# A change to a kernel

A Trainium2 kernel in raw Bass. Each change is traced through the code before it is run; then its result is given, and at the end why.

## The inputs

From the reference program:

~~~python
kernel_name = 'mk_adaln_attn_ffn_d1_seqx_r8_a2a8ef'
~~~

The reference program's inputs, by name, type and shape:

~~~text
x: float32 [64, 32, 512]
itok_B_0_15: int32 [64]
itok_B_2_6: int32 [64]
L0_cond_weights: float32 [16, 32, 32]
L0_attn_qkv_w: float32 [12288, 512]
L0_attn_out_w: float32 [512, 4096]
L0_attn_gate_w: float32 [4096, 512]
L0_attn_norm_w: float32 [4096]
L0_cond2_W_gate: float32 [1376, 512]
L0_cond2_W_up: float32 [1376, 512]
L0_cond2_W_down: float32 [512, 1376]
L0_cond2_A_gate: float32 [1, 16, 16, 512]
L0_cond2_B_gate: float32 [1, 16, 1376, 16]
L0_cond2_A_up: float32 [1, 16, 16, 512]
L0_cond2_B_up: float32 [1, 16, 1376, 16]
L0_cond2_A_down: float32 [1, 16, 16, 1376]
L0_cond2_B_down: float32 [1, 16, 512, 16]
L0_ffn_weight_real: float32 [512, 512]
L0_ffn_bias: float32 [512]
~~~

## The kernel

This version passes the check below. Parts that the changes do not touch are left out, as marked.

~~~python
from contextlib import ExitStack
import numpy as np
import concourse.bass as bass
from concourse import mybir
F32 = mybir.dt.float32
F32R = mybir.dt.float32r
I32 = mybir.dt.int32
U32 = mybir.dt.uint32
ALU = mybir.AluOpType
ACT = mybir.ActivationFunctionType
P = 128
BATCH, SEQ, HID = 64, 32, 512
TOK = BATCH * SEQ
KH = HID // P
NT = 512
NC = TOK // NT
TILES = TOK // P
TPC = NT // P
HEADS, D = 32, 128
CONDS, RANK = 16, 16
F = 1376
FC = -(-F // P)
EPS = 1e-5
HD = HEADS * D
FUNITS = FC * NC
GB = P // RANK
GT = GB * SEQ
NG = TOK // GT
GPC = NT // GT
FW_AT = [0, HID, 2 * HID, 3 * HID]
FP = len(FW_AT) - 1
HALF = TOK // 2
CPH = NC // 2
QUADS = HEADS // 4
SETS = 8 * QUADS
NSETS = 2 * SETS
P1, P5, P6, P2, P7, P3, P4 = range(7)
PLACE = [0, 1, 3, 2, 4, 5, 6]
ROLE = "bcbabcb"
G01, V0, V1, Q0, Q1, G23, Q2, Q3 = range(8)
GROUPS = [slice(0, 2), slice(2, 4), slice(4, 7)]
GROUP_OF = [0, 0, 1, 1, 2, 2, 2]
GROUP_END = [P5, P2, P4]
LEFT = [[(1, 0, "aa"), (1, 1, "bb"), (1, 2, "cc"), (2, 0, "de"), (2, 1, "ee")],
        [(1, 2, "aa")],
        [(1, 0, "cc"), (1, 1, "ee")],
        [(0, 2, "__"), (1, 0, "aa"), (1, 1, "bb"), (1, 2, "cc")]
        ] + 4 * [[(1, 0, "aa"), (1, 1, "bb"), (1, 2, "dd")]]
MIXED = [(c, k) for c in range(2) for k in range(4)]
UNITS = HEADS * NC
PAIRS = 2 * HEADS // 2
UPH = UNITS // 2
def wait(eng, sem, value):
    if not isinstance(value, int) or value > 0:
        eng.wait_ge(sem, value)
def ck(c):
    return slice(c * NT, (c + 1) * NT)
def col(n, w=P):
    return slice(n * w, (n + 1) * w)
def gathered(t):
    return t if t < TILES // 2 else TILES // 2 + t // TPC - CPH
def left_count(w):
    return w - 1
def sum_count(n):
    return n - 1
def released_by(w):
    return w - w % 8 + 2 if w % 8 in (1, 2) else w
def head_at(n):
    pos = n % 8
    if pos in (Q1, G23):
        return 4 * (n // 8) + pos - Q1
    if pos == Q3:
        return 4 * (n // 8) + 2
    if pos == G01 and n % SETS:
        return 4 * (n // 8) - 1
    return None
def outs_at(n):
    pos = n % 8
    if pos == Q2 or (pos == Q3 and (n + 1) % SETS):
        return 2 * (n // 8), pos - Q2
    if pos in (V0, V1) and n % SETS >= 8:
        return 2 * (n // 8) - 1, pos - V0
    if n == SETS + V0:
        return PAIRS // 2 - 1, 1
    return None
def outs_from(n):
    return P2 if n % 8 == V0 else P1
def qk_set(h):
    return 8 * (h // 4) + [Q0, Q1, Q2, Q3][h % 4]
def gate_set(h):
    return 8 * (h // 4) + (G01 if h % 4 < 2 else G23)
def build(nc, x_tok, x_t, cond_idx, rank_idx, consts, eye, cond_w, set_w, out_w, misc, a_w,
          ffn_w, b_w, bdown_w, lin_n, lin_t, bias, h_spill, x1_spill, out):
    with ExitStack() as ctx:
        def sem(name):
            return ctx.enter_context(nc.semaphore(name))
        def sb(name, shape, dt=F32, scope=ctx):
            return scope.enter_context(nc.sbuf_tensor(name, shape, dt))
        banks = [ctx.enter_context(nc.psum_tensor(f"bank{n}", [P, NT], F32)) for n in range(8)]
        bank_s, bank_o, bank_x0, bank_x1 = banks[4:]
        bank_out = [bank_x0, bank_x1]
        bank_q, bank_k, bank_g, bank_v = banks[:4]
        bank_f = [bank_s, bank_o, bank_x0, bank_x1]
        bank_bd = [bank_v, bank_q, bank_k]
        def bank_of(n, role):
            return banks[{"a": 2 - n % 2, "b": 3 * (n % 2), "c": 1 + n % 2}[role]]
# ... lines 107 to 119 left out
        t_hi = sb("t_hi", [P, 7, 2, NT], F32R, att)
# ... lines 121 to 212 left out
        def in_half(c):
            return ck(c % CPH)
        def acc_at(c, k=slice(None)):
            return accs[c // CPH][:, k, in_half(c)]
        def hx_hi_at(c, k=slice(None)):
            return hx_hi[c // CPH][:, k, in_half(c)]
        def hx_lo_at(c, k=slice(None)):
            return hx_lo[c // CPH][:, k, in_half(c)]
        ld_small, ld_late = sem("ld_small"), sem("ld_late")
        ld_gath = [sem(f"ld_gath{t}") for t in range(TILES // 2)] + [sem("ld_gath_c2"), sem("ld_gath_c3")]
# ... lines 223 to 232 left out
        t_sum, t_hi_done, t_lo_done = sem("t_sum"), sem("t_hi_done"), sem("t_lo_done")
# ... lines 234 to 261 left out
        def result_at(n, i):
            pos, r, c = n % 8, [0, 1, 0, 1][i], [0, 1, 1, 0][i]
            if pos in (V0, V1):
                at = TPC * c + 2 * (pos - V0)
                return vt[:, at:at + 2, col(r, 2 * D)]
            if pos in (G01, G23):
                return tg[:, int(pos == G23), r, c, :]
            return qk[:, r, c, :]
        def at_banks(g):
            return banks[0:2] if g < 4 else banks[4:6] if g == 4 else banks[6:8]
        def rank_bank(g):
            return banks[[2, 6, 2, 6, 4, 5, 4, 5][g]]
        def ag_at(g):
            if g < 4:
                return ag[:, g, :]
            return [ag_late[:, :], ag_more[:, 0, HALF:TOK], ag_more[:, 1, HALF:TOK], ag_late[:, :]][g - 4]
        def three(pe, dst, w_h, w_l, x_h, x_l, first, last, open_bank=False):
            pe.matmul(dst, w_h, x_h, start=first, stop=False, skip_group_check=open_bank)
            pe.matmul(dst, w_h, x_l, start=False, stop=False, skip_group_check=open_bank)
            return pe.matmul(dst, w_l, x_h, start=False, stop=last, skip_group_check=open_bank)
        block = ctx.enter_context(nc.Block())
        @block.sync
        def _(sp):
            def load_x(half, at):
                sp.dma_start(x_tiles[:, 4 * at:4 * at + 4, :], x_tok[:, 8 * half + 4 * at:8 * half + 4 * at + 4, :]
                             ).then_inc(ld_x[2 * half + at], 16)
            def load_raw(w):
                if w >= 3:
                    sp.wait_ge(s_lo_done, 3 * left_count(w - 2) + 3)
                sp.dma_start(raw[:, w % 2, 0:7:2, :], set_w[w % SETS]).then_inc(ld_raw[w % 2], 16)
            def load_wo(pair):
                if pair > 0:
                    sp.wait_ge(wo_lo_done, 2 * pair)
                sp.dma_start(raw_o[:, :, :], out_w[pair % 16]).then_inc(ld_wo, 16)
            def load_misc(pair):
                if pair >= 2:
                    sp.wait_ge(masked, 4 * (pair - 1))
                    sp.wait_ge(wo_lo_done, 2 * (pair - 1))
                sp.dma_start(mb[:, pair % 2], misc[pair % 16]).then_inc(ld_m[pair % 2], 16)
            sp.dma_start(cidx[:, :], cond_idx).then_inc(ld_small, 16)
            sp.dma_start(const[:, :], consts).then_inc(ld_small, 16)
            load_x(0, 0)
            sp.wait_ge(ld_gath[0], 16)
            load_x(0, 1)
            sp.dma_start(raw_first, set_w[0]).then_inc(ld_first, 16)
            sp.wait_ge(ld_gath[2 * TPC - 2], 16)
            load_raw(1)
            load_raw(2)
            sp.dma_start(ridx[:, :], rank_idx).then_inc(ld_late, 16)
            sp.dma_start(bias_sb[:, :], bias).then_inc(ld_late, 16)
            sp.dma_start(ident[:, :], eye).then_inc(ld_late, 16)
            load_misc(0)
            load_misc(1)
            sp.wait_ge(mix_done, 2 * KH)
            load_x(1, 0)
            load_x(1, 1)
            load_raw(3)
            sp.wait_ge(p_done, 7)
            load_wo(0)
            load_raw(4)
            load_raw(5)
            sp.wait_ge(mix_out, 3 * KH)
            for b in range(4):
# ... lines 325 to 384 left out
        def _(pool):
            def gather_mixing(c):
                for t in range(c * TPC, (c + 1) * TPC):
                    pool.indirect_dma_start(gath[:, t, :], None, cond_w,
                                            bass.IndirectOffsetOnAxis(ap=gidx[:, t:t + 1], axis=0)
                                            ).then_inc(ld_gath[gathered(t)], 16)
            def sums(w):
                r = raw[:, w % 2]
                a11, s1, a12, s2, a21, s4, a22 = (r[:, i, :] for i in range(7))
                done = 4 * left_count(w)
                pool.wait_ge(ld_raw[w % 2], 16 * ((w + 1) // 2))
                pool.tensor_tensor(s1, a21, a22, ALU.add).then_inc(s_sum, 1)
                pool.wait_ge(s_sum, done + 1)
                pool.tensor_tensor(a21, a11, a21, ALU.subtract).then_inc(s_sum, 1)
                pool.tensor_tensor(s2, s1, a11, ALU.subtract).then_inc(s_sum, 1)
                pool.wait_ge(s_sum, done + 3)
                pool.tensor_tensor(s4, a12, s2, ALU.subtract).then_inc(s_sum, 1)
            def add_square(u):
                at = sq_acc[:, ck(u % CPH)]
                pool.wait_ge(sq_done, u + 1)
                if u % UPH < CPH:
                    if u >= UPH:
                        pool.wait_ge(nrm_done, CPH * 2)
                    pool.tensor_copy(at, sq[:, u % 2, :]).then_inc(sq_added, 1)
                else:
                    pool.wait_ge(sq_added, u - 1)
                    pool.tensor_tensor(at, at, sq[:, u % 2, :], ALU.add).then_inc(sq_added, 1)
# ... lines 412 to 430 left out
            def gather_a(g):
                if g == NG - 1:
                    pool.wait_ge(at_done, 5)
                pool.indirect_dma_start(ag_at(g), None, a_w,
                                        bass.IndirectOffsetOnAxis(ap=aidx[:, g:g + 1], axis=0)
                                        ).then_inc(ld_ag[g], 16)
            def gather_lora(slot, par, c):
                for g in range(GPC):
                    n = GPC * c + g
                    pool.indirect_dma_start(lraw[:, slot, g, :], None, b_w,
                                            bass.IndirectOffsetOnAxis(ap=fidx[:, par, n:n + 1], axis=0)
                                            ).then_inc(ld_lw[slot], 16)
            def gather_bdown(c):
                for g in range(GPC):
                    n = GPC * c + g
                    pool.indirect_dma_start(bdg[c % 3][:, g, :], None, bdown_w,
                                            bass.IndirectOffsetOnAxis(ap=aidx[:, n:n + 1], axis=0)
                                            ).then_inc(ld_bd[c % 3], 16)
            def split_x1(c):
                pool.wait_ge(x1_hi, c + 1)
                if c >= CPH:
                    pool.wait_ge(at_done, 4)
                for k in range(KH):
                    pool.tensor_tensor(hx_lo_at(c, k), acc_at(c, k), hx_hi_at(c, k).bitcast(F32),
                                       ALU.subtract).then_inc(x1_lo, 1)
            def clear(c):
                pool.wait_ge(x1_lo, KH * (c + 1))
                pool.wait_ge(rank_done, GPC * (c + 1))
                pool.memset(acc_at(c), 0.0).then_inc(facc_zero, 1)
# ... lines 460 to 480 left out
            def next_lora(m, j):
                u, c, par, f = 8 * m + j, j % 4, j // 4 % 2, 2 * m + j // 4
                pool.wait_ge(lbl_done, u - 1)
                pool.wait_ge(la_done, u - 1)
                if c == 0 and not (isinstance(f, int) and f < 2):
                    pool.tensor_tensor(fidx[:, par, :], fidx[:, par, :], fstep[:, :], ALU.add
                                       ).then_inc(fidx_done, 1)
                    pool.wait_ge(fidx_done, f)
                pool.sem_inc(fidx_seen, 1)
                gather_lora(j % 2, par, c)
# ... lines 491 to 519 left out
        def _(pe):
            def mix_tile(t):
                pe.wait_ge(ld_x[t // TPC], 16)
                pe.wait_ge(mixw_done, 2 * t + 2)
                pe.wait_ge(mixw_more, 2 * t + 2)
                for k in range(KH):
                    mm = pe.matmul(banks[(KH * (t // TPC) + k + 4) % 8][:, col(t % TPC)], x_tiles[:, t, col(k)],
                                   mixw[:, t, :], start=True, stop=True)
                    if t % TPC == TPC - 1:
                        mm.then_inc(mix_done, 1)
            def mix(i, dst):
                c, k = MIXED[i % 8][0] + CPH * (i // 8), MIXED[i % 8][1]
                pe.wait_ge(ld_x[c], 16)
                pe.wait_ge(mixw_done, TILES + 4 * (c - CPH + 1))
                if i == 8:
                    pe.wait_ge(formed, 4)
                for t in range(TPC):
                    mm = pe.matmul(dst[:, col(t)], x_tiles[:, (c % CPH) * TPC + t, col(k)],
                                   mixw[:, c * TPC + t, :], start=True, stop=True)
                mm.then_inc(mix_done, 1)
# ... lines 540 to 575 left out
            def first_sums(i, r, c, signals):
                pe.wait_ge(ld_first, 16)
                pe.wait_ge(mix_out, KH)
                if c:
                    pe.wait_ge(mix_late, KH)
                for half in range(2):
                    for k in range(2):
                        mm = pe.matmul(banks[4 + i][:, :], raw_first[:, 2 * r + half, col(k)],
                                       mixed_at[2 * c + half][:, k, :], start=(half + k == 0),
                                       stop=(half + k == 2))
                mm.then_inc(p_done, signals)
            def score(h, c):
                u = 2 * h + c
                pe.wait_ge(formed, 4 * qk_set(h) + 4)
                wait(pe, masked, u)
                if u == UPH:
                    pe.wait_ge(ms_done, 1)
                for t in range(TPC):
                    for b in range(P // SEQ):
                        at = slice(t * P + b * SEQ, t * P + (b + 1) * SEQ)
                        mm = pe.matmul(bank_s[b * SEQ:(b + 1) * SEQ, col(t, SEQ)], qk[:, 1, c, at],
                                       qk[:, 0, c, at], start=True, stop=True)
                mm.then_inc(s_done, 1)
            def attend(h, c):
                u = 2 * h + c
                pe.wait_ge(masked, u + 1)
                pe.wait_ge(formed, 4 * (h // 4 * 8 + V1) + 4)
                wait(pe, t1_done, u)
                wait(pe, sq_done, u)
                if u == UPH:
                    pe.wait_ge(ms_done, 2)
                for t in range(TPC):
                    mm = pe.matmul(bank_o[:, col(t)], vt[:, TPC * c + t, col(h % 4)], sm[:, c, col(t)],
                                   start=True, stop=True)
                mm.then_inc(o_done, 1)
            def project_out(pair, c, n):
                g = (2 * pair + c) * KH + n
                pe.wait_ge(go_done, 4 * pair + 2 + c + 1)
                pe.wait_ge(wo_lo_done, 2 * pair + 2)
                wait(pe, out_acc, g - 1)
                if g < 2:
                    pe.wait_ge(mix_out, 3 * KH)
                for i in range(2):
                    mm = three(pe, bank_out[g % 2][:, :], wo_hi[:, i, col(n)], wo_lo[:, i, col(n)],
                               go_hi[:, i, c, :], go_lo[:, i, c, :], i == 0, i == 1)
                mm.then_inc(out_done, 1)
            def sum_squares(c, dst):
                pe.wait_ge(sq_added, UPH * (c // CPH + 1) - 1 + c % CPH)
                pe.wait_ge(ones_set, 1)
                if c % CPH == 0:
                    pe.wait_ge(masked, UPH * (c // CPH + 1))
                else:
                    pe.wait_ge(t1_done, UPH * (c // CPH + 1))
                pe.matmul(dst[:, :], ones[:, :], sq_acc[:, ck(c % CPH)], start=True, stop=True
                          ).then_inc(ss_done, 1)
            def after(n, j):
                h, outs = head_at(n), outs_at(n)
                if h is not None and j == P5:
                    score(h, 0)
                if outs and 0 <= j - outs_from(n) < KH:
                    project_out(*outs, j - outs_from(n))
                if n in (V1, Q0) and j < KH:
                    i = 8 + KH * (n - V1) + j
                    pe.wait_ge(mix_out, max(i - 1 - KH, KH))
                    pe.wait_ge(mix_late, KH)
                    mix(i, bank_out[i % 2])
                if h is not None and j == P2:
                    score(h, 1)
                    attend(h, 0)
                if h is not None and j == P4:
                    attend(h, 1)
            def tail(half):
                last = HEADS * (half + 1) - 1
                pair = last // 2
                n = SETS * (half + 1)
                project_out(pair - 1, 1, 0)
                project_out(pair - 1, 1, 1)
                score(last, 0)
                project_out(pair - 1, 1, 2)
                score(last, 1)
                project_out(pair - 1, 1, 3)
                attend(last, 0)
                if half == 0:
                    product(n, P1)
                else:
                    transpose_a(0)
                attend(last, 1)
                if half == 0:
                    product(n, P5)
                for k in range(KH):
                    project_out(pair, 0, k)
                if half == 1:
                    transpose_a(1)
# ... lines 669 to 671 left out
                if half == 1:
                    for k in range(KH):
                        project_out(pair, 1, k)
                sum_squares(2 * half + 1, bank_o)
                if half == 1:
# ... lines 677 to 684 left out
            def transpose_la(u, slot, chunk_loads):
                pe.wait_ge(ld_lw[slot], 16 * GPC * chunk_loads)
                wait(pe, lal_done, u)
                for g in range(GPC):
                    mm = pe.transpose(bank_v[:, col(g)], lraw[:, slot, g, col(2)], ident[:, :])
                mm.then_inc(la_done, 1)
            def transpose_a(g):
                if g == 0:
                    pe.wait_ge(formed, 4 * NSETS)
                    pe.wait_ge(ld_late, 48)
                pe.wait_ge(ld_ag[g], 16)
                wait(pe, at_copied, 2 * g)
                for m in range(2):
                    for k in range(KH):
                        mm = pe.transpose(at_banks(g)[m][:, col(k)], ag_at(g)[:, col(KH * m + k)], ident[:, :])
                mm.then_inc(at_done, 1)
# ... lines 701 to 742 left out
            def down_ranks(u, j):
                pe.wait_ge(fal_done, u + 1)
                pe.wait_ge(lal_done, u + 1)
                wait(pe, td_acc, u)
                for g in range(GPC):
                    mm = three(pe, bank_g[:, col(g, GT)], la_hi[:, j % 2, col(g)], la_lo[:, j % 2, col(g)],
                               fa_hi[:, col(g, GT)], fa_lo[:, col(g, GT)], True, True)
                mm.then_inc(td_done, 1)
# ... lines 751 to 753 left out
                def downs():
                    for n in range(KH):
                        g = KH * (u - 1) + n
                        if n == 0 and (u - 1) % 4 == 0:
                            pe.wait_ge(fl_done, FP * bf + FP)
                        if isinstance(u, int) and u == 1 and n == 0:
                            pe.wait_ge(at_copied, 10)
                        wait(pe, f_acc, g - 3)
                        at = slice(FW_AT[2] + n * P, FW_AT[2] + (n + 1) * P)
                        three(pe, bank_f[n][:, :], fw_hi[bpar][:, at], fw_lo[bpar][:, at],
                              fa_hi[:, :], fa_lo[:, :], True, True).then_inc(fo_done, 1)
# ... lines 765 to 811 left out
            def linear(c):
                pe.wait_ge(yl_done if c else yl0_done, KH * max(c, 1))
                for o in range(KH):
                    n = KH * c + o
                    if n >= 4:
                        pe.wait_ge(res_act, n - 3)
                    for k in range(KH):
                        pe.matmul(banks[4 + n % 4][:, :], sgn[:, k, col(o)], y_hi[:, c % 2, k, :],
                                  start=(k == 0), stop=False)
                        mm = pe.matmul(banks[4 + n % 4][:, :], sgn[:, k, col(o)], y_lo[:, c % 2, k, :],
                                       start=False, stop=(k == KH - 1))
                    mm.then_inc(lin_done, 1)
# ... lines 824 to 829 left out
        def _(act):
            def mix_copy(i, src, dst):
                act.wait_ge(mix_done, i + 1)
                act.activation(dst, src[:, :], ACT.Copy).then_inc(mix_out, 1)
            def right_hi(half, j):
                if j in (P1, P2, P3):
                    if half:
                        act.wait_ge(ld_h[int(j != P1)], 32)
                    elif j == P3:
                        act.wait_ge(mix_late, KH)
                    else:
                        act.wait_ge(mix_out, {P1: 2, P2: 4}[j])
                else:
                    act.wait_ge(t_sum, 4 * half + {P5: 1, P6: 2, P7: 3, P4: 4}[j])
                if half:
                    act.wait_ge(p_done, 7 * (SETS - 1) + j + 1)
                act.activation(t_hi[:, j], t_from[j][half], ACT.Copy).then_inc(t_hi_done, 1)
            def left_hi(w, g):
                act.wait_ge(s_sum, 4 * left_count(w) + [1, 3, 4][g])
                if w >= 3:
                    act.wait_ge(p_done, 7 * released_by(w - 2) + GROUP_END[g] + 1)
                act.activation(s_hi[:, w % 2, GROUPS[g], :], raw[:, w % 2, GROUPS[g], :], ACT.Copy
                               ).then_inc(s_hi_done, 1)
            def out_hi(pair):
                act.wait_ge(ld_wo, 16 * pair + 16)
                wait(act, out_done, 2 * KH * pair)
                if pair == 0:
                    act.wait_ge(mix_done, 4 * KH)
                act.wait_ge(ld_m[pair % 2], 16 * (pair // 2) + 16)
                for i in range(2):
                    act.activation(wo_hi[:, i, :], raw_o[:, i, :], ACT.Copy,
                                   scale=mb[:, pair % 2, i, P:P + 1]).then_inc(wo_hi_done, 1)
            def snap_copy(n, i):
                act.wait_ge(p_done, 7 * n + i + 1)
                if n >= 2:
                    act.wait_ge(joined, 3 * sum_count(n - 1) + i + 1)
                act.activation(snap[:, i, :], bank_of(n, "bcb"[i])[:, :], ACT.Copy).then_inc(snapped, 1)
            def form(n, i):
# ... lines 868 to 873 left out
                else:
                    act.wait_ge(p_done, 7 * n + 7)
                    src = bank_of(n, "b")[:, :]
                    if pos in (V0, V1):
                        src = src.rearrange("p (t f) -> p t f", t=2)
                act.activation(dst, src, func, scale=scale).then_inc(formed, 1)
            def square(u):
                act.wait_ge(o_done, u + 1)
                wait(act, sq_added, u - 1)
                act.activation(sq[:, u % 2, :], bank_o[:, :], ACT.Square).then_inc(sq_done, 1)
            def gate_hi(u):
                h, c = u // 2, u % 2
                pair = h // 2
                act.wait_ge(t1_done, u + 1)
                if pair > 0:
                    act.wait_ge(out_done, KH * (2 * (pair - 1) + c + 1))
                else:
                    act.wait_ge(h_stored, 64)
                if pair == PAIRS // 2:
                    act.wait_ge(x1_done, 2)
                act.activation(go_hi[:, h % 2, c, :], t1[:, :], ACT.Copy).then_inc(goh_done, 1)
            def form_first(i):
                at = result_at(0, [0, 3, 2, 1][i])
                act.wait_ge(p_done, [1, 2, 3, 7][i])
                act.activation(at, banks[4 + i][:, :], ACT.Tanh, scale=0.5).then_inc(formed, 1)
            def mixing_more(t):
                act.wait_ge(mixw_zero, 1)
                act.wait_ge(ld_gath[t], 16)
                for b in range(2, 4):
                    rows = slice(SEQ * b, SEQ * (b + 1))
                    act.activation(mixw[rows, t, rows], gath[rows, t, :], ACT.Copy).then_inc(mixw_more, 1)
            def root(half):
                act.wait_ge(rec_done, 2 * half + 2)
                act.activation(sq_acc[:, :], sq_acc[:, :], ACT.Sqrt).then_inc(rstd_done, 1)
            def prepare(n, slot):
                for w, g, at in LEFT[n % 8]:
                    if at[0] == slot and 2 < n + w < NSETS:
                        left_hi(n + w, g)
            def mixed_out(n, i):
                if n in (V1, Q0):
                    i += 8 + KH * (n - V1)
                    mix_copy(i, bank_out[i % 2], hst[:, i - 8, :])
            def first_set():
                def mixed(i):
                    mix_copy(i, banks[(i + 4) % 8], mixed_at[i // 2][:, i % 2, :])
                act.wait_ge(warm, 1)
                act.activation(alpha[:, :], alpha[:, :], ACT.Silu)
                for t in range(TPC + 2):
                    mixing_more(t)
                mixed(0)
                mixing_more(TPC + 2)
                mixing_more(TPC + 3)
                mixed(1)
                mixed(2)
                mixed(3)
                right_hi(0, P1)
                left_hi(1, 0)
                right_hi(0, P5)
                left_hi(1, 1)
                left_hi(1, 2)
                left_hi(2, 0)
                right_hi(0, P6)
                left_hi(2, 1)
                right_hi(0, P2)
                form_first(0)
                right_hi(0, P7)
                left_hi(2, 2)
                right_hi(0, P3)
                right_hi(0, P4)
                for i in range(1, 4):
                    form_first(i)
            def one_set(n):
                h, before = head_at(n), head_at(n - 1) if n % SETS else None
                if before is not None:
                    square(2 * before + 1)
                prepare(n, "_")
                if n != SETS:
                    snap_copy(n, 0)
                    if before is not None:
                        gate_hi(2 * before + 1)
                    mixed_out(n, 0)
                    prepare(n, "a")
                    if n == SETS - 1:
                        right_hi(1, P1)
                    snap_copy(n, 1)
                else:
                    for j in (P6, P2, P7, P3):
                        right_hi(1, j)
                    prepare(n, "a")
                    prepare(n, "b")
                mixed_out(n, 1)
                if n != SETS:
                    prepare(n, "b")
                if n % 8 == G01 and n % SETS:
                    out_hi(n // 8 * 2 - 1)
                snap_copy(n, 2)
                if n == SETS:
                    right_hi(1, P4)
                mixed_out(n, 2)
                prepare(n, "c")
                prepare(n, "d")
                if n % 8 == Q0 and n > Q0:
                    out_hi(n // 8 * 2)
                if n == SETS + Q0:
                    root(0)
                form(n, 0)
                mixed_out(n, 3)
                if h is not None:
                    square(2 * h)
                    gate_hi(2 * h)
                form(n, 1)
                prepare(n, "e")
                form(n, 2)
                form(n, 3)
                if n == SETS - 1:
                    right_hi(1, P5)
                if n == Q0:
                    out_hi(0)
            def tail(half):
# ... lines 993 to 999 left out
                if half == 0:
                    snap_copy(n, 0)
                square(2 * last + 1)
                if half == 0:
                    snap_copy(n, 1)
                gate_hi(2 * last + 1)
            def x1_his(c):
                if c < CPH:
                    act.wait_ge(ld_acc0, 16 * CPH)
                else:
                    act.wait_ge(x1_done, 2 * c + 2)
                act.activation(hx_hi_at(c), acc_at(c), ACT.Copy).then_inc(x1_hi, 1)
            def copy_at(g):
                act.wait_ge(at_done, g + 1)
                if g < 2:
                    act.wait_ge(go_done, UNITS)
                else:
                    act.wait_ge(rank_done, g - 1)
                for m in range(2):
                    act.activation(agt[:, g % 2, col(m, HID)], at_banks(g)[m][:, :], ACT.Copy
                                   ).then_inc(at_copied, 1)
# ... lines 1021 to 1025 left out
            def ffn_hi(f, p, par):
                act.wait_ge(ld_f[p], 16 * f + 16)
                at = slice(FW_AT[p], FW_AT[p + 1])
                act.activation(fw_hi[par][:, at], fraw[:, at], ACT.Copy).then_inc(fh_done, 1)
            def ranks_hi(c):
                act.wait_ge(rank_masked, GPC * (c + 1))
                if c == 2:
                    act.wait_ge(at_done, 7)
                act.activation(rk_hi[:, :, ck(c)], rk[:, :, ck(c)], ACT.Copy).then_inc(rk_hi_done, 1)
            def lora_hi(u, slot, slot_loads):
                act.wait_ge(ld_lw[slot], 16 * GPC * slot_loads)
                act.activation(lb_hi[:, slot, :, :], lraw[:, slot, :, 0:2 * P], ACT.Copy).then_inc(lbh_done, 1)
                act.wait_ge(la_done, u + 1)
                act.activation(la_hi[:, slot, :], bank_v[:, 0:GPC * P], ACT.Copy).then_inc(lah_done, 1)
# ... lines 1040 to 1089 left out
            def y_his(c):
                for o in range(KH):
                    n = KH * c + o
                    act.wait_ge(y_done, n + 1)
                    if c >= 2 and o == 0:
                        act.wait_ge(lin_done, KH * (c - 1))
                    act.activation(y_hi[:, c % 2, o, :], acc_at(c, o), ACT.Copy).then_inc(yh_done, 1)
# ... lines 1097 to 1110 left out
        def _(dve):
# ... lines 1112 to 1116 left out
            def mixing_tile(t):
                dve.wait_ge(ld_gath[t], 16)
                for b in range(2):
                    rows = slice(SEQ * b, SEQ * (b + 1))
                    dve.tensor_copy(mixw[rows, t, rows], gath[rows, t, :]).then_inc(mixw_done, 1)
            def mixing_weights(c):
                ts = slice(c * TPC, (c + 1) * TPC)
                dve.wait_ge(ld_gath[gathered(c * TPC)], 16 * TPC)
                for b in range(P // SEQ):
                    rows = slice(SEQ * b, SEQ * (b + 1))
                    dve.tensor_copy(mixw[rows, ts, rows], gath[rows, ts, :]).then_inc(mixw_done, 1)
            def right_lo(half, j):
                dve.wait_ge(t_hi_done, 7 * half + j + 1)
                dve.tensor_tensor(t_lo[:, j], t_from[j][half], t_hi[:, j].bitcast(F32), ALU.subtract
                                  ).then_inc(t_lo_done, 1)
            def right_sum(half, i):
                dst, a, b = [(h_t1, h_b12, h_b11), (h_t2, h_b22, h_t1), (h_t3, h_b22, h_b12),
                             (h_t4, h_b21, h_t2)][i]
                if half:
                    dve.wait_ge(ld_h[0 if i == 0 else 1], 32)
                    dve.wait_ge(t_lo_done, 7 + [P1, P5, P1, P6][i] + 1)
                else:
                    dve.wait_ge(mix_out, 2 if i == 0 else KH)
                    dve.wait_ge(mix_late, 2 if i == 0 else KH)
                wait(dve, t_sum, 4 * half + i)
                dve.tensor_tensor(dst[half], a[half], b[half], ALU.subtract).then_inc(t_sum, 1)
            def left_lo(w, g):
                dve.wait_ge(s_hi_done, 3 * left_count(w) + g + 1)
                dve.tensor_tensor(s_lo[:, w % 2, GROUPS[g], :], raw[:, w % 2, GROUPS[g], :],
                                  s_hi[:, w % 2, GROUPS[g], :].bitcast(F32), ALU.subtract
                                  ).then_inc(s_lo_done, 1)
            def out_lo(pair):
                for i in range(2):
                    dve.wait_ge(wo_hi_done, 2 * pair + i + 1)
                    dve.scalar_tensor_tensor(out=wo_lo[:, i, :], in0=raw_o[:, i, :],
                                             scalar=mb[:, pair % 2, i, P:P + 1],
                                             in1=wo_hi[:, i, :].bitcast(F32), op0=ALU.mult,
                                             op1=ALU.subtract).then_inc(wo_lo_done, 1)
            def join(n, i):
                j, role, part = [(P2, "a", 0), (P7, "b", 1), (P3, "c", 2)][i]
                pos = n % 8
                dst, src, add = result_at(n, i), bank_of(n, role)[:, :], snap[:, part, :]
                if pos in (V0, V1):
                    src, add = (a.rearrange("p (t f) -> p t f", t=2) for a in (src, add))
                dve.wait_ge(p_done, 7 * n + j + 1)
                dve.wait_ge(snapped, 3 * sum_count(n) + part + 1)
                if i == 0 and n in (1, SETS):
                    dve.wait_ge(t_lo_done, 7 * (n // SETS) + 7)
                if i == 0 and pos == V0:
                    wait(dve, o_done, n - V0)
                if i == 1 and head_at(n) is not None:
                    dve.wait_ge(s_done, 2 * head_at(n) + 2)
                dve.tensor_tensor(dst, src, add, ALU.add).then_inc(joined, 1)
            def mask(u):
                h, c = u // 2, u % 2
                m = mb[:, h // 2 % 2, h % 2, 0:P]
                dve.wait_ge(s_done, u + 1)
                dve.wait_ge(ld_m[h // 2 % 2], 16 * (h // 4) + 16)
                wait(dve, o_done, u - 1)
                dve.tensor_tensor(sm[:, c, :].rearrange("p (t b n) -> p t b n", t=TPC, n=SEQ),
                                  bank_s[:, 0:P].rearrange("p (t n) -> p t n", t=TPC).unsqueeze(2)
                                  .to_broadcast([P, TPC, P // SEQ, SEQ]),
                                  m.rearrange("p (b n) -> p b n", n=SEQ).unsqueeze(1)
                                  .to_broadcast([P, TPC, P // SEQ, SEQ]),
                                  ALU.mult).then_inc(masked, 1)
            def gate_value(u):
                h, c = u // 2, u % 2
                dve.wait_ge(sq_done, u + 1)
                dve.wait_ge(formed, 4 * gate_set(h) + 4)
                wait(dve, go_done, u)
                dve.scalar_tensor_tensor(out=t1[:, :], in0=tg[:, h // 2 % 2, h % 2, c, :], scalar=1.0,
                                         in1=bank_o[:, :], op0=ALU.add, op1=ALU.mult).then_inc(t1_done, 1)
            def gate_lo(u):
                h, c = u // 2, u % 2
                dve.wait_ge(goh_done, u + 1)
                if h // 2 == PAIRS // 2:
                    dve.wait_ge(x1_done, 2 * CPH)
                dve.tensor_tensor(go_lo[:, h % 2, c, :], t1[:, :], go_hi[:, h % 2, c, :].bitcast(F32),
                                  ALU.subtract).then_inc(go_done, 1)
            def add_out(pair, c, n):
                g = (2 * pair + c) * KH + n
                at = acc1[:, n, ck(c)]
                dve.wait_ge(out_done, g + 1)
                if pair % (PAIRS // 2) == 0:
                    if pair:
                        dve.wait_ge(x1_stored, 16 * CPH)
                    dve.tensor_copy(at, bank_out[g % 2][:, :]).then_inc(out_acc, 1)
                else:
                    dve.tensor_tensor(at, at, bank_out[g % 2][:, :], ALU.add).then_inc(out_acc, 1)
            def mean(c, src):
                at = sq_acc[:, ck(c % CPH)]
                dve.wait_ge(ss_done, c + 1)
                dve.tensor_scalar(at, src[:, :], 4.0 / HD, EPS, ALU.mult, ALU.add).then_inc(ms_done, 1)
                dve.wait_ge(ms_done, c + 1)
                dve.reciprocal(at, at).then_inc(rec_done, 1)
            def scale_o(c, i):
                at = acc1[:, 2 * i:2 * i + 2, in_half(c)]
                dve.wait_ge(rstd_done, c // CPH + 1)
                dve.wait_ge(out_acc, KH * PAIRS * (c // CPH + 1))
                dve.tensor_tensor(at, at, sq_acc[:, in_half(c)].unsqueeze(1).to_broadcast([P, 2, NT]),
                                  ALU.mult).then_inc(nrm_done, 1)
            def add_x(c, i):
                at = acc1[:, 2 * i:2 * i + 2, in_half(c)]
                if c < CPH:
                    x = xst[:, c, :].rearrange("p (k n) -> p k n", k=KH)[:, 2 * i:2 * i + 2, :]
                else:
                    x = xst1[:, 2 * i:2 * i + 2, in_half(c)]
                dve.wait_ge(nrm_done, 2 * c + i + 1)
                dve.wait_ge(ld_xt[c], 16)
                dve.tensor_tensor(at, at, x, ALU.add).then_inc(x1_done, 1)
            def prepare(n, slot):
                for w, g, at in LEFT[n % 8]:
                    if at[1] == slot and 2 < n + w < NSETS:
                        left_lo(n + w, g)
            def added(n, after):
                if outs_at(n) and 0 <= after - outs_from(n) < KH:
                    add_out(*outs_at(n), after - outs_from(n))
            def first_set():
                for i in range(KH, 2 * KH):
                    dve.wait_ge(mix_done, i + 1)
                    dve.tensor_copy(mixed_at[i // 2][:, i % 2, :], banks[(i + 4) % 8][:, :]).then_inc(mix_late, 1)
                    if i == KH + 1:
                        right_sum(0, 0)
                right_lo(0, P1)
                left_lo(1, 0)
                right_lo(0, P5)
                left_lo(1, 1)
                left_lo(1, 2)
                left_lo(2, 0)
                right_sum(0, 1)
                right_lo(0, P6)
                left_lo(2, 1)
                right_lo(0, P2)
                right_sum(0, 2)
                right_lo(0, P7)
                left_lo(2, 2)
                right_sum(0, 3)
                right_lo(0, P3)
                right_lo(0, P4)
            def rank_rows():
                dve.wait_ge(ld_late, 48)
                dve.tensor_scalar(aidx[:, :], ridx[:, :], float(RANK), const[:, 1:2], ALU.mult, ALU.add
                                  ).then_inc(ridx_done, 1)
                dve.wait_ge(ridx_done, 1)
                for par in range(2):
                    dve.tensor_scalar(fidx[:, par, :], aidx[:, :], float(par * CONDS * RANK), None, ALU.add
                                      ).then_inc(ridx_done, 1)
            def one_set(n):
                h, before = head_at(n), head_at(n - 1) if n % SETS else None
                if n == SETS:
                    pair = PAIRS // 2 - 1
                    add_out(pair, 0, 0)
                    right_sum(1, 1)
                    add_out(pair, 0, 1)
                    add_out(pair, 0, 2)
                    right_lo(1, P6)
                    right_sum(1, 2)
                    add_out(pair, 0, 3)
                    right_lo(1, P2)
                    right_sum(1, 3)
                    right_lo(1, P7)
                    right_lo(1, P3)
                    prepare(n, "a")
                    prepare(n, "b")
                    right_lo(1, P4)
                    join(n, 0)
                    join(n, 1)
                    prepare(n, "c")
                    prepare(n, "e")
                    join(n, 2)
                    return
                if before is not None:
                    gate_value(2 * before + 1)
                prepare(n, "_")
                added(n, P1)
                if h is not None:
                    mask(2 * h)
                if before is not None:
                    gate_lo(2 * before + 1)
                prepare(n, "a")
                if n == SETS + V0:
                    mean(0, bank_s)
                if n == SETS + Q1:
                    scale_o(1, 0)
                added(n, P5)
                prepare(n, "b")
                if n == SETS + Q1:
                    add_x(0, 0)
                    add_x(0, 1)
                if n % 8 == V0 and n % SETS > 8:
                    out_lo(n // 8 * 2 - 1)
                added(n, P6)
                prepare(n, "c")
                join(n, 0)
                if h is not None:
                    mask(2 * h + 1)
                added(n, P2)
                prepare(n, "d")
                if n % 8 == G01:
                    join(n, 1)
                if h is not None:
                    gate_value(2 * h)
                if n % 8 != G01:
                    join(n, 1)
                if n in (V0, V1):
                    mixing_weights(CPH + n - V0)
                added(n, P7)
                if n == SETS - 1:
                    right_lo(1, P1)
                if h is not None and n != SETS + Q1:
                    gate_lo(2 * h)
                prepare(n, "e")
                join(n, 2)
                if n == SETS - 1:
                    right_sum(1, 0)
                added(n, P3)
                added(n, P4)
                if n == Q0:
                    out_lo(0)
                    rank_rows()
                if n % 8 == Q0 and n > Q0:
                    out_lo(n // 8 * 2)
                if n == SETS + V0:
                    mean(1, bank_o)
                if n == SETS + Q0:
                    scale_o(0, 0)
                    scale_o(0, 1)
                if n == SETS + Q1:
                    scale_o(1, 1)
                    add_x(1, 0)
                    add_x(1, 1)
                    gate_lo(2 * h)
            def tail(half):
                last = HEADS * (half + 1) - 1
                pair = last // 2
                gate_value(2 * last - 1)
                add_out(pair - 1, 1, 0)
                if half == 0:
                    right_lo(1, P5)
                mask(2 * last)
                add_out(pair - 1, 1, 1)
                mask(2 * last + 1)
                add_out(pair - 1, 1, 2)
                add_out(pair - 1, 1, 3)
                gate_lo(2 * last - 1)
                gate_value(2 * last)
# ... lines 1363 to 1374 left out
            def mask_ranks(g):
                dve.wait_ge(rank_done, g + 1)
                dve.tensor_tensor(rk[:, :, col(g, GT)].rearrange("p m (b s) -> p m b s", s=SEQ),
                                  rank_bank(g)[:, :].rearrange("p (m b s) -> p m b s", m=2, s=SEQ),
                                  const[:, 2:2 + GB].unsqueeze(1).unsqueeze(3).to_broadcast([P, 2, GB, SEQ]),
                                  ALU.mult).then_inc(rank_masked, 1)
            def norm(c):
                for i in range(2):
                    scale_o(c, i)
                for i in range(2):
                    add_x(c, i)
            def ranks_lo(c):
                dve.wait_ge(rk_hi_done, c + 1)
                dve.tensor_tensor(rk_lo[:, :, ck(c)], rk[:, :, ck(c)], rk_hi[:, :, ck(c)].bitcast(F32),
                                  ALU.subtract).then_inc(rk_lo_done, 1)
            def lora_lo(u, slot):
                dve.wait_ge(lbh_done, u + 1)
                dve.tensor_tensor(lb_lo[:, slot, :, :], lraw[:, slot, :, 0:2 * P],
                                  lb_hi[:, slot, :, :].bitcast(F32), ALU.subtract).then_inc(lbl_done, 1)
                dve.wait_ge(lah_done, u + 1)
                dve.tensor_tensor(la_lo[:, slot, :], bank_v[:, 0:GPC * P],
                                  la_hi[:, slot, :].bitcast(F32), ALU.subtract).then_inc(lal_done, 1)
            def ffn_lo(f, p, par):
                dve.wait_ge(fh_done, FP * f + p + 1)
                at = slice(FW_AT[p], FW_AT[p + 1])
                dve.tensor_tensor(fw_lo[par][:, at], fraw[:, at], fw_hi[par][:, at].bitcast(F32),
                                  ALU.subtract).then_inc(fl_done, 1)
            def add_down(u, c, n):
                dve.wait_ge(fo_done, KH * u + n + 1)
                dve.tensor_tensor(acc_at(c, n), acc_at(c, n), bank_f[n][:, :], ALU.add).then_inc(f_acc, 1)
            def add_td(u, c):
                dve.wait_ge(td_done, u + 1)
                dve.tensor_tensor(td[:, ck(c)], td[:, ck(c)], bank_g[:, :], ALU.add).then_inc(td_acc, 1)
# ... lines 1408 to 1457 left out
            def mask_td(c):
                dve.wait_ge(td_acc, FUNITS - NC + c + 1)
                at = td[:, ck(c)].rearrange("p (g b s) -> p g b s", g=GPC, s=SEQ)
                half = const[:, 2:2 + GB].unsqueeze(1).unsqueeze(3).to_broadcast([P, GPC, GB, SEQ])
                dve.tensor_tensor(at, at, half, ALU.mult).then_inc(td_masked, 1)
            def add_bdown(c):
                for o in range(KH):
                    n = KH * c + o
                    dve.wait_ge(bd_done, n + 1)
                    dve.tensor_tensor(acc_at(c, o), acc_at(c, o), bank_bd[n % 3][:, :], ALU.add
                                      ).then_inc(y_done, 1)
# ... lines 1469 to 1479 left out
            def y_los(c):
                for o in range(KH):
                    n = KH * c + o
                    dve.wait_ge(yh_done, n + 1)
                    dve.tensor_tensor(y_lo[:, c % 2, o, :], acc_at(c, o),
                                      y_hi[:, c % 2, o, :].bitcast(F32), ALU.subtract).then_inc(yl_done, 1)
# ... lines 1486 to 1497 left out
def decay_masks():
    layer, layers = 1, 32
    base = np.float32(1.0 / 2.0 ** (8.0 / HEADS))
    factor = np.float32(1.0 - layer / (layers - 1 + 1e-05) + 1e-05)
    slope = base ** (np.arange(HEADS, dtype=np.float32) + 1) * factor
    diff = np.arange(SEQ)[None, :] - np.arange(SEQ)[:, None]
    one = np.where(diff >= 0, np.exp(-slope[:, None, None] * np.maximum(diff, 0)), 0.0) * 0.5
    full = np.zeros((HEADS, P, P), np.float32)
    for b in range(P // SEQ):
        full[:, b * SEQ:(b + 1) * SEQ, b * SEQ:(b + 1) * SEQ] = one
    return full
def kernel(**inputs):
# ... lines 1510 to 1514 left out
    def chunked(w):
        return np.asarray(w).reshape(-1, KH, P).transpose(2, 1, 0)
    def blocks(top, bottom):
        halves = [w.reshape(-1, 2, 2, P).transpose(1, 3, 2, 0) for w in (top, bottom)]
        return np.stack([halves[0][0], halves[0][1], halves[1][0], halves[1][1]], 1)
# ... lines 1520 to 1534 left out
    def padded(w, axis):
        shape = list(w.shape)
        shape[axis] = FC * P - F
        return np.concatenate([w, np.zeros(shape, w.dtype)], axis)
    def hidden(w):
        return padded(np.asarray(w), 0).reshape(FC, P, KH, P).transpose(0, 3, 2, 1).reshape(FC, P, HID)
# ... lines 1541 to 1543 left out
    def ranks(w):
        w = padded(np.asarray(w)[0], 1).transpose(0, 2, 1).reshape(CONDS * RANK, FC, P)
        return w.transpose(1, 0, 2).reshape(FC * CONDS * RANK, P)
# ... lines 1547 to 1569 left out
    args = {n: nc.dram_tensor(n + "_dram", a.shape, mybir.dt.from_np(a.dtype), kind="ExternalInput").ap()
            for n, a in arrays.items()}
    out = nc.dram_tensor("out_dram", (KH, P, TOK), F32, kind="ExternalOutput").ap()
    h_spill = nc.dram_tensor("h_spill_dram", (4, P, 2, NT), F32, kind="Internal").ap()
    x1_spill = nc.dram_tensor("x1_spill_dram", (CPH, P, KH, NT), F32, kind="Internal").ap()
# ... lines 1575 to 1579 left out
~~~

## The check

Each version is built for the chip and then run in the instruction-level simulator with its race detector on. The run must end, and the outputs must be finite and agree with the reference within bounds. A version can fail by a data race, a semaphore race, a deadlock, NaN or inf, wrong values, a read of memory that it has not written, or a refusal by the build. The simulator fills memory that was never written with NaN and refuses most reads of bytes that still belong to an earlier tile.

## Change 1, to the kernel above

~~~diff
--- before.py
+++ after.py
@@ -41,8 +41,8 @@
 GROUPS = [slice(0, 2), slice(2, 4), slice(4, 7)]
 GROUP_OF = [0, 0, 1, 1, 2, 2, 2]
 GROUP_END = [P5, P2, P4]
-LEFT = [[(1, 0, "aa"), (1, 1, "bb"), (1, 2, "cc"), (2, 0, "de"), (2, 1, "ee")],
-        [(1, 2, "aa")],
+LEFT = [[(1, 0, "aa"), (1, 1, "bb"), (1, 2, "cc"), (2, 0, "de")],
+        [(1, 1, "__"), (1, 2, "aa")],
         [(1, 0, "cc"), (1, 1, "ee")],
         [(0, 2, "__"), (1, 0, "aa"), (1, 1, "bb"), (1, 2, "cc")]
         ] + 4 * [[(1, 0, "aa"), (1, 1, "bb"), (1, 2, "dd")]]
@@ -83,8 +83,9 @@
     if n == SETS + V0:
         return PAIRS // 2 - 1, 1
     return None
-def outs_from(n):
-    return P2 if n % 8 == V0 else P1
+def pieces(n, j):
+    first, second = (P7, P4) if n % 8 == V0 else (P6, P7)
+    return {first: (0, 1), second: (2, 3)}.get(j, ()) if outs_at(n) else ()
 def qk_set(h):
     return 8 * (h // 4) + [Q0, Q1, Q2, Q3][h % 4]
 def gate_set(h):
@@ -303,6 +304,7 @@
             load_x(0, 0)
             sp.wait_ge(ld_gath[0], 16)
             load_x(0, 1)
+            sp.wait_ge(ld_gath[TPC], 16)
             sp.dma_start(raw_first, set_w[0]).then_inc(ld_first, 16)
             sp.wait_ge(ld_gath[2 * TPC - 2], 16)
             load_raw(1)
@@ -632,8 +634,8 @@
                 h, outs = head_at(n), outs_at(n)
                 if h is not None and j == P5:
                     score(h, 0)
-                if outs and 0 <= j - outs_from(n) < KH:
-                    project_out(*outs, j - outs_from(n))
+                for k in pieces(n, j):
+                    project_out(*outs, k)
                 if n in (V1, Q0) and j < KH:
                     i = 8 + KH * (n - V1) + j
                     pe.wait_ge(mix_out, max(i - 1 - KH, KH))
@@ -932,30 +934,36 @@
                 left_hi(1, 1)
                 left_hi(1, 2)
                 left_hi(2, 0)
+                right_hi(0, P2)
                 right_hi(0, P6)
                 left_hi(2, 1)
-                right_hi(0, P2)
                 form_first(0)
+                right_hi(0, P3)
+                form_first(1)
+                left_hi(2, 2)
+                form_first(2)
                 right_hi(0, P7)
-                left_hi(2, 2)
-                right_hi(0, P3)
+                snap_copy(1, 0)
                 right_hi(0, P4)
-                for i in range(1, 4):
-                    form_first(i)
+                snap_copy(1, 1)
+                form_first(3)
+                snap_copy(1, 2)
             def one_set(n):
                 h, before = head_at(n), head_at(n - 1) if n % SETS else None
+                prepare(n, "_")
                 if before is not None:
                     square(2 * before + 1)
-                prepare(n, "_")
                 if n != SETS:
-                    snap_copy(n, 0)
+                    if n > 1:
+                        snap_copy(n, 0)
                     if before is not None:
                         gate_hi(2 * before + 1)
                     mixed_out(n, 0)
                     prepare(n, "a")
                     if n == SETS - 1:
                         right_hi(1, P1)
-                    snap_copy(n, 1)
+                    if n > 1:
+                        snap_copy(n, 1)
                 else:
                     for j in (P6, P2, P7, P3):
                         right_hi(1, j)
@@ -966,7 +974,8 @@
                     prepare(n, "b")
                 if n % 8 == G01 and n % SETS:
                     out_hi(n // 8 * 2 - 1)
-                snap_copy(n, 2)
+                if n > 1:
+                    snap_copy(n, 2)
                 if n == SETS:
                     right_hi(1, P4)
                 mixed_out(n, 2)
@@ -1229,8 +1238,8 @@
                     if at[1] == slot and 2 < n + w < NSETS:
                         left_lo(n + w, g)
             def added(n, after):
-                if outs_at(n) and 0 <= after - outs_from(n) < KH:
-                    add_out(*outs_at(n), after - outs_from(n))
+                for k in pieces(n, after):
+                    add_out(*outs_at(n), k)
             def first_set():
                 for i in range(KH, 2 * KH):
                     dve.wait_ge(mix_done, i + 1)
@@ -1244,13 +1253,13 @@
                 left_lo(1, 2)
                 left_lo(2, 0)
                 right_sum(0, 1)
+                right_lo(0, P2)
                 right_lo(0, P6)
+                right_sum(0, 2)
                 left_lo(2, 1)
-                right_lo(0, P2)
-                right_sum(0, 2)
+                right_sum(0, 3)
                 right_lo(0, P7)
                 left_lo(2, 2)
-                right_sum(0, 3)
                 right_lo(0, P3)
                 right_lo(0, P4)
             def rank_rows():
@@ -1285,9 +1294,9 @@
                     prepare(n, "e")
                     join(n, 2)
                     return
+                prepare(n, "_")
                 if before is not None:
                     gate_value(2 * before + 1)
-                prepare(n, "_")
                 added(n, P1)
                 if h is not None:
                     mask(2 * h)
@@ -1300,9 +1309,6 @@
                     scale_o(1, 0)
                 added(n, P5)
                 prepare(n, "b")
-                if n == SETS + Q1:
-                    add_x(0, 0)
-                    add_x(0, 1)
                 if n % 8 == V0 and n % SETS > 8:
                     out_lo(n // 8 * 2 - 1)
                 added(n, P6)
@@ -1323,7 +1329,10 @@
                 added(n, P7)
                 if n == SETS - 1:
                     right_lo(1, P1)
-                if h is not None and n != SETS + Q1:
+                if n == SETS + Q1:
+                    add_x(0, 0)
+                    add_x(0, 1)
+                elif h is not None:
                     gate_lo(2 * h)
                 prepare(n, "e")
                 join(n, 2)
~~~

### Trace

1. The hunks in order.
- `LEFT`: entry (2, 1, "ee") leaves row 0 and (1, 1, "__") enters row 1. Touches `s_hi`, `s_lo`, `s_hi_done`, `s_lo_done`.
- `outs_from` becomes `pieces`: output projections now run in pairs, after P6/P7, or after P7/P4 for V0. Touches `bank_out`, `out_done`, `out_acc`.
- SP: a wait on `ld_gath[TPC]` before `raw_first` is loaded.
- PE `after`: loops over `pieces`.
- ACT `first_set`: `right_hi` order becomes P1, P5, P2, P6, P3, P7, P4. `form_first` and the three `snap_copy(1, ...)` are interleaved. Touches `t_hi`, `t_hi_done`, `snap`, `snapped`, `formed`.
- ACT `one_set`: `prepare(n, "_")` goes first, and the `snap_copy` calls are skipped for n = 1.
- DVE `added`: loops over `pieces`.
- DVE `first_set`: `right_lo` order becomes P1, P5, P2, P6, P7, P3, P4, with the `right_sum` calls moved up. Touches `t_lo`, `t_lo_done`, `t_sum`.
- DVE `one_set`: `prepare(n, "_")` goes first. `add_x(0, ...)` moves to where `gate_lo` was skipped at SETS + Q1.

2. LEFT. Do the `s_hi_done` counts still match? `left_lo` waits `3 * left_count(w) + g + 1`. For n = 8, row 0 splits w = 10 group 0 in the "d" slot. At n = 9, row 1 gives w = 10 group 1 at "_" and group 2 at "a". The order for w = 10 remains 0, 1, 2 and follows w = 9. At n = 1, "_" would name w = 2, but `2 < n + w` rejects it, and `first_set` has already split that set. At n = 64 the early DVE path still has no group 1 to do, and n = 65 does it. The counts agree on both engines.

3. `pieces`. For n = 9 (V0, pair 1, c = 0), `outs_at` gives 2 * 1 - 1 = 1. PE does k = 0, 1 after P7 and 2, 3 after P4. k = 2 has g = 10, so it waits `out_acc` 9. DVE's `added(n, P7)` does k = 0, 1 (g = 8, 9), which brings `out_acc` to 10 before `join(n, 2)`. Each n runs k = 0..3 once. For other positions DVE's `added(n, P6)` precedes `join(n, 0)`, while PE issues k = 0, 1 after P6, so no cycle appears there. `bank_out` still alternates on g % 2 and is guarded by `out_acc`.

4. SP wait. `gathered(4)` is 4, so `ld_gath[4]` is the gather of tile 4, and 16 is its full increment. The Trainium skill's DMA page says only the full 16 means the data landed. No reset of it is printed, and that gather depends on nothing from `raw_first`. It closes as a delay.

5. ACT `first_set`, deadlock. `form_first(0..2)` wait `p_done` 1, 2, 3, which come from `first_sums`. That function needs `ld_first`, `mix_out` >= 4 and `mix_late` >= 4. `mixed(0..3)` precede on ACT, and DVE's copies depend only on `mix_done`. `right_hi(0, P2)` needs `mix_out` 4, already given. `right_hi(0, P6)` needs `t_sum` 2, and DVE's `right_sum(0, 1)` precedes its `right_lo(0, P2)`. `snap_copy(1, 0)` needs `p_done` 8, the first product of set 1. The product function's waits are left out, so its dependence on `t_lo_done` is not judged. No cycle shows in the printed lines.

6. ACT `first_set`, counts. Does each `right_lo` still wait for its own high part? The wait is `dve.wait_ge(t_hi_done, 7 * half + j + 1)`, unchanged. The numbering `P1, P5, P6, P2, P7, P3, P4 = range(7)` is also unchanged: P6 is 2, P2 is 3, P7 is 4, P3 is 5, P4 is 6. The ACT increments now arrive as P1 = 1, P5 = 2, P2 = 3, P6 = 4, P3 = 5, P7 = 6, P4 = 7.
- P1 waits 1 and P5 waits 2: right.
- P2 is first on DVE and waits 4, so P2 and P6 are both complete.
- P6 waits 3, which by itself does not cover the fourth increment. The preceding DVE wait for 4 has already been passed, so P6 is safe.
- P7 waits 5. The fifth increment is now P3's. P7's own is the sixth.

7. Is P7's high part ordered in some other way? The DVE work between `right_lo(0, P6)` and `right_lo(0, P7)` is `right_sum(0, 2)`, `left_lo(2, 1)` and `right_sum(0, 3)`. Their waits are `mix_out`, `mix_late`, `t_sum` 2 and 3, and `s_hi_done` 3 * 1 + 1 + 1 = 5. On ACT, `left_hi(2, 1)`, which gives that fifth `s_hi_done`, precedes `form_first(0)`, hence precedes P3 and P7. Nothing there follows `right_hi(0, P7)`. So the read `t_hi[:, j].bitcast(F32)` with j = 4 has no order against `act.activation(t_hi[:, j], ...)` with j = 4.

8. Will the timing expose it? After P3, ACT runs `form_first(1)`, `left_hi(2, 2)` and `form_first(2)`, then `right_hi(0, P7)`. Those include a group of three tiles and two tanh results, while DVE needs only the fifth increment. The read very probably comes before the write. It is the first use of that slot of `t_hi` by this kernel's printed lines, so the bytes may also be NaN. In either case the two accesses are unordered, and `t_lo[:, P7]` is wrong afterwards. In the earlier order P7 was the fifth `right_hi`, so 5 was exact.

9. The later `right_lo` calls: P3 waits 6 and P4 waits 7, both covered (P3 is fifth). Half 1 on ACT is P1, P5, then P6, P2, P7, P3, P4, in index order, so it stays exact. `t_lo_done` in half 0 now counts P2 third and P6 fourth. Whether set 1's product of P6 waits for 3 or more lies in a left-out line.

10. Snaps of set 1. `snapped` goes 1, 2, 3 in order from `first_set`, and the `n > 1` guards prevent a second copy. `join(1, i)` waits `3 * 0 + part + 1`. This agrees.

11. SETS + Q1. ACT's `gate_hi` waits `x1_done` 2. DVE reaches `add_x(0, ...)` after `join(n, 0)`, `mask`, `gate_value` and `join(n, 1)`. Its snaps come earlier on ACT than that `gate_hi(2 * h)`, so there is no cycle. `gate_lo(2 * h)` still runs at the end, after `add_x(1, ...)`.

12. Weighing. The certain fault is step 7: `right_lo(0, P7)` waits for a count that P3 now satisfies, so the DVE read and the ACT write of `t_hi[:, P7]` are unordered on every schedule. It is met at the start of the kernel, before any output. Since all increments of `t_hi_done` come from one engine in order, this is not a semaphore race. A read of the unwritten slot is the secondary possibility. The forecast is a data race reported on `t_hi`.

Verdict before the run: it fails with a data race (chance of passing: 4 in 100).

### Result

The version failed with a data race.

~~~text
RaceCondition: Single-core race (core 0)
WRITE(t_hi) without proper synchronization with prior op READ(t_hi) which is DVE instruction #37, but this WRITE is only synchronized with DVE instructions through #34.
Prior Instruction I-24189 : DVE TensorTensor wait:S[t_hi_done]>=5 out=[dt.float32r@t_lo_set+4096:[[7168, 128], [1, 1024]]] in=[dt.float32@tg_set+2048:[[4096, 128], [1, 1024]], dt.float32@t_hi_set+4096:[[7168, 128], [1, 1024]]] op=AluOpType.subtract  update:S[t_lo_done]++1
Current Instruction I-19440 : ACT Activation wait:S[t_sum]>=3 out=[dt.float32r@t_hi_set+4096:[[7168, 128], [1, 1024]]] in=[dt.float32@tg_set+2048:[[4096, 128], [1, 1024]], 0, 1, 0] func=ActivationFunctionType.Copy  update:S[t_hi_done]++1
~~~

## Trying a fix

Step 6 found it: DVE #37 reads `t_hi` at 4096, P7's slot, after `t_hi_done` >= 5, P3's increment. The wait needs ACT's own order. The same slip likely exists at `t_lo_done` in a left-out product wait, so DVE's P6 goes back before P2.

~~~diff
--- before.py
+++ after.py
@@ -1136,5 +1136,6 @@
                     dve.tensor_copy(mixw[rows, ts, rows], gath[rows, ts, :]).then_inc(mixw_done, 1)
             def right_lo(half, j):
-                dve.wait_ge(t_hi_done, 7 * half + j + 1)
+                place = j if half else [0, 1, 3, 2, 5, 4, 6][j]
+                dve.wait_ge(t_hi_done, 7 * half + place + 1)
                 dve.tensor_tensor(t_lo[:, j], t_from[j][half], t_hi[:, j].bitcast(F32), ALU.subtract
                                   ).then_inc(t_lo_done, 1)
@@ -1254,6 +1255,6 @@
                 left_lo(2, 0)
                 right_sum(0, 1)
+                right_lo(0, P6)
                 right_lo(0, P2)
-                right_lo(0, P6)
                 right_sum(0, 2)
                 left_lo(2, 1)
~~~

In half 0 P7 now waits for 6 and P6 for 4, their own increments, and `t_lo_done` again counts in index order. ACT reaches its sixth `right_hi` with `t_sum` 3, which DVE has already given, so no cycle shows. Half 1 keeps its counts. The remaining risk is a left-out wait or alias that meets the new order of `first_set`, or a later fault hidden until now. A pass is more likely than not. Chance of passing: 77 in 100.

The patched version passed the check.

The run confirms that waits by place in ACT's order (6 for P7, 4 for P6) cure the race on `t_hi`; the patched version was not run on a chip. ACT keeps the changed order. The patch gives up DVE's P2 before P6. That swap rests on a guess at a left-out product wait, and no run tested it alone, so its need is not proven.

## Why change 1 failed

The rule comes from the code: a count names a term only if the terms increment the semaphore in the order that the wait assumes. Before the change ACT split the terms in index order, so `7 * half + j + 1` was exact. The Trainium skill's architecture page calls unsynchronised access by two engines to the same memory a real hazard, so a chip could compute `t_lo` of P7 from stale bytes (not run).

The trace in hindsight. Steps 6 and 7 decided it, and both hold.

Step 2, "still has no group 1 to do", is false: row 0 keeps (1, 1, "bb"), so at n = 64 DVE splits group 1 of w = 65. Before the change it also did w = 66 there.

Step 5, "DVE's copies depend only on `mix_done`", is false for the last two: `right_sum(0, 0)` stands ahead of them in the DVE queue and waits `mix_out` 2. Its "`mix_late` >= 4" holds only for c = 1. Neither changes the outcome.

Step 8's timing was a guess; the message agrees that the read came first. Its "In either case" is too strong: `t_lo[:, P7]` is wrong only where the read comes before ACT has written the bytes, and the missing order alone does not fix that. Steps 5 and 9 left product's waits open. The patched version puts P6 third again in `t_lo_done`, so its pass does not settle whether P2 could stay ahead of P6 on DVE.

To carry over. When a reordering moves increments of a semaphore whose waits are computed from a term's index, list the increments in the producer's new order and compare each wait with the position of its own term, also counting larger waits that the consumer has already passed and any other wait that orders the two accesses.
